# A change to a kernel

A Trainium2 kernel in Tile. Each change is traced through the code before it is run; then its result is given, and at the end why.

## The inputs

From the reference program:

~~~python
kernel_name = 'mk_seq_postln_d1_jaxref_r4_f3922a'
_drawn_inputs = setup_inputs
def setup_inputs(seed: int=0):
    np.random.seed(seed)
    _w = jnp.asarray
    def _L0_attn_setup():
        import jax, jax.numpy as jnp
        import numpy as np
        B, SEQ, EMBED, HEADS = (1, 1024, 1024, 16)
        HEAD_DIM = EMBED // HEADS
        ROT = 64
        MASKED_BIAS = -1000000000.0
        def _rotate_every_two(x):
            x1 = x[..., ::2]
            x2 = x[..., 1::2]
            return jnp.stack((-x2, x1), axis=-1).reshape(x.shape)
        def _apply_rope(x, sin, cos):
            sin = jnp.repeat(sin, 2, axis=-1)[None, :, None, :]
            cos = jnp.repeat(cos, 2, axis=-1)[None, :, None, :]
            return x * cos + _rotate_every_two(x) * sin
        key = jax.random.key(seed)
        ks = jax.random.split(key, 5)
        s = 0.02
        return {'hidden_states': jax.random.normal(ks[0], (B, SEQ, EMBED), jnp.float32), 'w_q': jax.random.normal(ks[1], (EMBED, EMBED), jnp.float32) * s, 'w_k': jax.random.normal(ks[2], (EMBED, EMBED), jnp.float32) * s, 'w_v': jax.random.normal(ks[3], (EMBED, EMBED), jnp.float32) * s, 'w_out': jax.random.normal(ks[4], (EMBED, EMBED), jnp.float32) * s}
    _L0_attn_in = _L0_attn_setup()
    def _L0_ffn_setup():
        import jax, jax.numpy as jnp
        import numpy as np
        key = jax.random.key(seed)
        k1, k2, k3 = jax.random.split(key, 3)
        B, S, D_in, D_out = (4, 512, 1024, 1024)
        x = jax.random.normal(k1, (B, S, D_in), dtype=jnp.float32)
        weight = jax.random.randint(k2, (D_out, D_in), -32, 32, dtype=jnp.int32).astype(jnp.int8)
        scales = (jax.random.uniform(k3, (D_out,), dtype=jnp.float32) * 0.002 + 0.0005).astype(jnp.float16)
        return {'x': x, 'weight': weight, 'scales': scales}
    _L0_ffn_in = _L0_ffn_setup()
    _d = {'L0_attn_hidden_states': _L0_attn_in['hidden_states'], 'L0_attn_w_q': _L0_attn_in['w_q'], 'L0_attn_w_k': _L0_attn_in['w_k'], 'L0_attn_w_v': _L0_attn_in['w_v'], 'L0_attn_w_out': _L0_attn_in['w_out'], 'L0_ffn_weight': _L0_ffn_in['weight'], 'L0_ffn_scales': _L0_ffn_in['scales']}
    _x0 = _d['L0_attn_hidden_states']
    _d['L0_attn_hidden_states'] = jax.random.normal(jax.random.fold_in(jax.random.key(seed), 1), (4, 512, 1024), dtype=_x0.dtype)
    del _x0
    return _d
def setup_inputs(seed=0):
    import zlib
    import numpy as np
    out = dict(_drawn_inputs(seed))
    spreads = {}
    factors = {}
    for name, (base, spread) in spreads.items():
        noise = np.random.default_rng([zlib.crc32(name.encode()), seed]).standard_normal(out[name].shape)
        drawn = base * np.exp(spread * noise) if base else spread * noise
        out[name] = jnp.asarray(drawn.astype(out[name].dtype))
    for name, factor in factors.items():
        out[name] = (out[name] * factor).astype(out[name].dtype)
    return out
~~~

## The kernel

This version passes the check below.

~~~python
from contextlib import ExitStack
import concourse.bass as bass
import concourse.tile as tile
from concourse import mybir
from concourse.bass import ts
from concourse.masks import make_identity
from concourse._compat import with_exitstack
FP = mybir.dt.float32
FR = mybir.dt.float32r
HP = mybir.dt.float16
I8 = mybir.dt.int8
I32 = mybir.dt.int32
AF = mybir.ActivationFunctionType
ALU = mybir.AluOpType
AX = mybir.AxisListType
P = 128
B, S, E, H, D = 4, 512, 1024, 16, 64
NC = E // P
NHP = H // 2
NI = S // P
EPS = 1e-5
SCALE = 0.125
MASKED = -1.0e9 * SCALE
KEPT = 3.4028234e38
ORDER = (1, 6, 2, 5, 3, 7, 4)
WEIGHT = {1: "A11", 2: "A12", 3: "S4", 4: "A22", 5: "S1", 6: "S2", 7: "S3"}
RIGHT = {1: "B11", 2: "B21", 3: "B22", 4: "T4", 5: "T1", 6: "T2", 7: "T3"}
@with_exitstack
def attention_ffn_kernel(
    ctx: ExitStack,
    tc: tile.TileContext,
    xT: bass.AP,
    x: bass.AP,
    wq: bass.AP,
    wk: bass.AP,
    wv: bass.AP,
    wo: bass.AP,
    w8: bass.AP,
    scales: bass.AP,
    cos: bass.AP,
    sin: bass.AP,
    out: bass.AP,
):
    nc = tc.nc
    PSUM = bass.MemoryType.PSUM
    ADD, SUB = ALU.add, ALU.subtract
    const = ctx.enter_context(tc.tile_pool(name="const", bufs=1))
    fixed = ctx.enter_context(tc.tile_pool(name="fixed", bufs=1))
    ao = [tc.dram_tile([P, NHP, S], FP, name=f"ao_{b}") for b in range(B)]
    wqk_s = [[tc.dram_tile([P, 4, 512], FP, name=f"ws_{w}_{m}") for m in range(4)] for w in range(2)]
    wo_s = [tc.dram_tile([P, 4, 512], FP, name=f"wos_{c}") for c in range(4)]
    r1 = fixed.tile([P, 60 * 256], FP, name="r1")
    va_sb = [fixed.tile([P, NHP, S], FP, name=f"va_{b}") for b in range(B)]
    def at(kb, inner):
        return r1[:, kb * 256 : kb * 256 + 4 * inner].rearrange("p (c o) -> p c o", c=4)
    def quarter(t, k, n):
        return t[:, 4 * k : 4 * k + 4, 256 * n : 256 * n + 256]
    def right_sums(R, which=(1, 2, 3, 4), engine=nc.vector):
        for n in which:
            a0, a1 = (("B12", "B11"), ("B22", "T1"), ("B22", "B12"), ("B21", "T2"))[n - 1]
            a0, a1 = R[a0], R[a1]
            if n == 3:
                R["T3"] = R["B12"]
            engine.tensor_tensor(R[f"T{n}"], a0, a1, SUB)
    pjp = ctx.enter_context(tc.tile_pool(name="pj", bufs=2, space=PSUM))
    pds = ExitStack()
    pdp = pds.enter_context(tc.tile_pool(name="pd", bufs=3, space=PSUM))
    pe = ExitStack()
    ident = const.tile([P, P], FP, name="ident")
    mask = const.tile([P, P], FP, name="mask")
    cos_sb = const.tile([P, 2, S], FP, name="cos_sb")
    sin_sb = const.tile([P, 2, S], FP, name="sin_sb")
    eps_sb = const.tile([P, 1], FP, name="eps_sb")
    warm = pjp.tile([P, 512], FP, tag="pj", name="warm")
    nc.vector.memset(sin_sb[:, 0, :], 0.0)
    for _ in range(2):
        nc.tensor.matmul(warm, lhsT=sin_sb[:, 0, :P], rhs=sin_sb[:, 0, :], start=True, stop=True)
    with tc.tile_pool(name="xv", bufs=2) as xvp, tc.tile_pool(name="tv", bufs=1) as tvp, tc.tile_pool(
        name="ws", bufs=1
    ) as wsp:
        VA = {"A11": 0, "S2": 8, "A12": 16, "S4": 24, "S1": 32, "S3": 40, "A22": 48}
        VA = {n: at(kb, 512) for n, kb in VA.items()}
        A21 = VA["S3"]
        rights = {}
        def right_v(b):
            t = xvp.tile([P, NC, S], FP, tag="xv", name=f"xv_{b}")
            R = {f"B{k + 1}{n + 1}": quarter(t, k, n) for k in range(2) for n in range(2)}
            for n in (1, 2, 4):
                R[f"T{n}"] = tvp.tile([P, 4, 256], FP, tag=f"t{n}", name=f"tv{n}_{b}")
            rights[b] = R
            return t, R
        t, R = right_v(0)
        for k, blk in ((0, "A11"), (1, "A12")):
            for c in range(4):
                nc.sync.dma_start(out=t[:, 4 * k + c, :256], in_=xT[0, :, 4 * k + c, :256])
                nc.sync.dma_start(out=VA[blk][:, c, :], in_=wv[:, 4 * k + c, :512])
        nc.sync.dma_start(out=t[:, :, 256:], in_=xT[0, :, :, 256:])
        nc.sync.dma_start(out=VA["A22"], in_=wv[:, 4:, 512:])
        nc.sync.dma_start(out=A21, in_=wv[:, :4, 512:])
        right_sums(R)
        def after_start(t):
            nc.vector.tensor_copy(t, VA["S2"][:1, 3, :1])
        for h in range(2):
            h = slice(2 * h, 2 * h + 2)
            nc.vector.tensor_tensor(VA["S1"][:, h, :], A21[:, h, :], VA["A22"][:, h, :], ADD)
            nc.vector.tensor_tensor(VA["S2"][:, h, :], VA["S1"][:, h, :], VA["A11"][:, h, :], SUB)
        for h in range(2):
            h = slice(2 * h, 2 * h + 2)
            nc.vector.tensor_tensor(VA["S3"][:, h, :], VA["A11"][:, h, :], A21[:, h, :], SUB)
            nc.vector.tensor_tensor(VA["S4"][:, h, :], VA["A12"][:, h, :], VA["S2"][:, h, :], SUB)
        make_identity(nc, ident)
        nc.gpsimd.memset(mask, KEPT)
        nc.gpsimd.affine_select(
            out=mask,
            in_=mask,
            pattern=[[-1, P]],
            compare_op=ALU.is_ge,
            fill=MASKED,
            base=0,
            channel_multiplier=1,
        )
        nc.gpsimd.memset(eps_sb, EPS)
        def values_of(b):
            R = rights.pop(b)
            va = va_sb[b]
            def at_va(h, n):
                return va[:, 4 * h : 4 * h + 4, 256 * n : 256 * n + 256].rearrange(
                    "p h (i d) -> p i h d", i=2
                )
            tiles, sums = {}, {}
            for p in (1, 2, 4, 6, 5, 3, 7) if b == 0 else ORDER:
                first = {2: 1}.get(p, p) if b else p
                if first == p:
                    tiles[p] = pdp.tile([P, 2, 512], FP, tag="d", name=f"pv_{b}_{p}")
                ps = tiles[first]
                for i in range(2):
                    for c in range(4):
                        nc.tensor.matmul(
                            ps[:, i, :],
                            lhsT=R[RIGHT[p]][:, c, ts(i, P)],
                            rhs=VA[WEIGHT[p]][:, c, :],
                            start=(first == p and c == 0),
                            stop=(c == 3),
                            skip_group_check=True,
                        )
                ps4 = ps.rearrange("p i (h d) -> p i h d", h=4)
                if p == 1:
                    sums["U"] = tvp.tile([P, 2, 512], FP, tag="u", name=f"vu_{b}")
                    nc.scalar.copy(sums["U"], ps)
                elif p == 2 and b:
                    nc.scalar.copy(at_va(0, 0), ps4)
                elif p == 2:
                    nc.vector.tensor_add(at_va(0, 0), ps4, sums["U"].rearrange("p i (h d) -> p i h d", h=4))
                elif p == 6:
                    nc.vector.tensor_add(sums["U"], ps, sums["U"])
                elif p == 5:
                    sums["V"] = tvp.tile([P, 2, 512], FP, tag="v", name=f"vv_{b}")
                    nc.vector.tensor_add(sums["V"], ps, sums["U"])
                elif p == 3:
                    nc.vector.tensor_add(at_va(0, 1), ps4, sums["V"].rearrange("p i (h d) -> p i h d", h=4))
                elif p == 7:
                    W = sums["W"] = tvp.tile([P, 2, 512], FP, tag="w", name=f"vw_{b}")
                    nc.vector.tensor_add(W, ps, sums["U"])
                    nc.vector.tensor_add(at_va(1, 1), ps4, sums["V"].rearrange("p i (h d) -> p i h d", h=4))
                    if b == 0:
                        nc.vector.tensor_add(
                            at_va(1, 0), at_va(1, 0), W.rearrange("p i (h d) -> p i h d", h=4)
                        )
                elif b == 0:
                    nc.scalar.copy(at_va(1, 0), ps4)
                else:
                    nc.vector.tensor_add(at_va(1, 0), ps4, sums["W"].rearrange("p i (h d) -> p i h d", h=4))
        def weight_sums(name, blocks, dst):
            w = wsp.tile([P, 4, 512], FP, tag="w", name=f"w_{name}")
            if name == "q0":
                for n in range(4):
                    after_start(w[:1, n, :1])
            for n, blk in enumerate(blocks):
                o = w[:, n, :]
                nc.gpsimd.dma_start(out=o.rearrange("p (c o) -> p c o", o=blk.shape[-1]), in_=blk)
            r = wsp.tile([P, 4, 512], FP, tag="s", name=f"s_{name}")
            for n, a0, a1, op in (
                (0, w[:, 2], w[:, 3], ADD),
                (1, r[:, 0], w[:, 0], SUB),
                (2, w[:, 0], w[:, 2], SUB),
                (3, w[:, 1], r[:, 1], SUB),
            ):
                nc.gpsimd.tensor_tensor(r[:, n], a0, a1, op)
            nc.gpsimd.dma_start(out=dst, in_=r)
        with tc.manual_schedule(engines={mybir.EngineType.PE}):
            for b in range(B):
                if b + 1 < B:
                    t, R = right_v(b + 1)
                    if b == 0:
                        for late in (t, cos_sb, sin_sb):
                            after_start(late[:1, 0, :1])
                    nc.sync.dma_start(out=t, in_=xT[b + 1])
                if b == 0:
                    nc.sync.dma_start(out=cos_sb, in_=cos)
                    nc.sync.dma_start(out=sin_sb, in_=sin)
                values_of(b)
                if b + 1 < B:
                    right_sums(R)
                if b < 2:
                    for m in range(2 * b, 2 * b + 2):
                        for k, w in enumerate((wq, wk)):
                            blocks = [w[2 * m + a][:, 4 * e : 4 * e + 4, :] for a in range(2) for e in range(2)]
                            weight_sums(f"{'qk'[k]}{m}", blocks, wqk_s[k][m])
                elif b == 2:
                    for c in range(4):
                        blocks = [
                            wo[:, 4 * e + c : 4 * e + c + 1, ts(a, 512)] for a in range(2) for e in range(2)
                        ]
                        weight_sums(f"o{c}", blocks, wo_s[c])
    late = ctx.enter_context(tc.tile_pool(name="late", bufs=1))
    xp = ctx.enter_context(tc.tile_pool(name="x", bufs=4))
    NG = B * NI // 2
    rows = [(b * NI + i, b * NI + i + NI // 2) for b in range(B) for i in range(NI // 2)]
    OA = {"A11": 0, "S2": 32, "A12": 40, "S1": 16, "S4": 8, "S3": 48, "A22": 24}
    OA = {n: at(kb, 512) for n, kb in OA.items()}
    x_sb, Bs = {}, {}
    lo_o, hi_o = slice(0, 512), slice(512, E)
    oprod = {}
    def load_ao(b):
        t = va_sb[2 * (b % 2)]
        for h in range(2):
            nc.sync.dma_start(out=t[:, 4 * h : 4 * h + 4, :], in_=ao[b][:, 4 * h : 4 * h + 4, :])
        R = {f"B{k + 1}{n + 1}": quarter(t, k, n) for k in range(2) for n in range(2)}
        flat = va_sb[1].rearrange("p h s -> p (h s)")
        for k, n in enumerate((1, 2, 4)):
            R[f"T{n}"] = flat[:, ts(k, 1024)].rearrange("p (c s) -> p c s", c=4)
        Bs[b] = R
    def load_x(g):
        for t in rows[g]:
            x_sb[t] = xp.tile([P, E], FP, tag="x", name=f"x_{t}")
            nc.sync.dma_start(out=x_sb[t], in_=x[ts(t, P), :])
    def load_wo():
        for p in ORDER:
            n = WEIGHT[p]
            if n[0] == "A":
                a, e = int(n[1]) - 1, int(n[2]) - 1
                nc.sync.dma_start(out=OA[n], in_=wo[:, 4 * e : 4 * e + 4, ts(a, 512)])
            else:
                for c in range(4):
                    nc.sync.dma_start(out=OA[n][:, c, :], in_=wo_s[c][:, int(n[1]) - 1, :])
    def out_product(g, p, c, pool, tag):
        b, i = divmod(g, NI // 2)
        first = {2: 1}.get(p, p)
        if first == p and c == 0:
            oprod[g, p] = pool.tile([P, 512], FP, tag=tag, name=f"y_{g}_{p}")
        ps = oprod[g, first]
        nc.tensor.matmul(
            ps,
            lhsT=Bs[b][RIGHT[p]][:, c, ts(i, P)],
            rhs=OA[WEIGHT[p]][:, c, :],
            start=(first == p and c == 0),
            stop=(c == 3),
            skip_group_check=True,
        )
        if c < 3:
            return
        xa, xb = (x_sb[t] for t in rows[g])
        if p == 1:
            oprod[g, "U"] = late.tile([P, 512], FP, tag="u", name=f"u_{g}")
            nc.scalar.copy(oprod[g, "U"], ps)
        elif p == 2:
            nc.vector.tensor_add(xa[:, lo_o], ps, xa[:, lo_o])
        elif p == 6:
            nc.vector.tensor_add(oprod[g, "U"], ps, oprod[g, "U"])
        elif p == 5:
            V = late.tile([P, 512], FP, tag="v", name=f"v_{g}")
            nc.vector.tensor_add(V, ps, oprod[g, "U"])
            nc.gpsimd.tensor_add(xb[:, lo_o], V, xb[:, lo_o])
            nc.gpsimd.tensor_add(xb[:, hi_o], V, xb[:, hi_o])
        elif p == 3:
            nc.vector.tensor_add(xb[:, lo_o], ps, xb[:, lo_o])
        elif p == 7:
            W = late.tile([P, 512], FP, tag="w", name=f"w_{g}")
            nc.vector.tensor_add(W, ps, oprod[g, "U"])
            nc.vector.tensor_add(xb[:, hi_o], ps, xb[:, hi_o])
            nc.gpsimd.tensor_add(xa[:, hi_o], W, xa[:, hi_o])
            norm(xb, f"a{rows[g][1]}")
        elif p == 4:
            nc.vector.tensor_add(xa[:, hi_o], ps, xa[:, hi_o])
            norm(xa, f"a{rows[g][0]}")
    stp = ctx.enter_context(tc.tile_pool(name="st2", bufs=4))
    def norm(r, name, stats=None):
        if stats is None:
            stats = stp.tile([P, 2, 6], FP, tag="stats", name=f"stats_{name}")
            for n in range(2):
                nc.vector.bn_stats(stats[:, n, :], r[:, ts(n, 512)])
        mv = stp.tile([P, 2], FP, tag="mv", name=f"mv_{name}")
        nc.vector.bn_aggr(mv, stats)
        rstd = stp.tile([P, 1], FP, tag="rstd", name=f"rstd_{name}")
        nc.scalar.activation(rstd, mv[:, 1:2], AF.Sqrt, bias=eps_sb)
        nc.vector.reciprocal(rstd, rstd)
        nc.vector.tensor_scalar(r, r, mv[:, 0:1], rstd, ALU.subtract, ALU.mult)
    swap = [p ^ 1 for p in range(32)]
    GROUPS = [((0, 0), (1, P)), ((2, 0),), ((3, 0),)]
    WIDE = (3 * P, 3 * P, 4 * P)
    NB = 13
    with tc.tile_pool(name="rope", bufs=2) as ropep, tc.tile_pool(name="qk", bufs=2) as qkp, tc.tile_pool(
        name="pr", bufs=1
    ) as prp, tc.tile_pool(name="prT", bufs=1) as prTp, tc.tile_pool(name="st", bufs=3) as st1, tc.tile_pool(
        name="ot", bufs=2
    ) as otp:
        units = [(b, hp) for b in range(B) for hp in range(NHP)]
        NU = len(units)
        NS = NU // 2
        qk, prod, rights, weights, held, first = {}, {}, {}, {}, [], []
        XB = {"B11": 0, "B21": 4, "B22": 12, "T1": 16, "T2": 20, "T4": 24}
        XB = {n: at(kb, 256) for n, kb in XB.items()}
        X3 = [at(8, 256), at(28, 256)]
        def load_blocks(b, *names):
            if b not in rights:
                rights[b] = dict(XB)
                rights[b]["B12"] = X3[b % 2]
            for n in names:
                k, j = int(n[1]) - 1, int(n[2]) - 1
                nc.sync.dma_start(out=rights[b][n], in_=quarter(xT[b], k, j))
        def load_su(s):
            b, m = divmod(s, NS // B)
            for j, p in enumerate(ORDER):
                n = WEIGHT[p]
                for k, w in enumerate((wq, wk)):
                    t = at(32 + 4 * j + 2 * k, P)
                    if n[0] == "A":
                        a, e = int(n[1]) - 1, int(n[2]) - 1
                        nc.sync.dma_start(out=t, in_=w[2 * m + a][:, 4 * e : 4 * e + 4, :])
                    else:
                        src = wqk_s[k][m][:, int(n[1]) - 1, :].rearrange("p (c o) -> p c o", c=4)
                        nc.sync.dma_start(out=t, in_=src)
                    weights[k, p] = t
        def rope(u, raw):
            rot = ropep.tile([P, 2, S], FP, tag="rot", name=f"rot_{u}", bufs=1)
            nc.vector.stream_shuffle(rot, raw, swap)
            nc.vector.tensor_mul(rot, rot, sin_sb)
            held.append(lambda: nc.vector.tensor_mul(raw, raw, cos_sb))
            t = qkp.tile([P, 2, S], FP, tag="qk", name=f"qk_{u}")
            held.append(lambda: nc.vector.tensor_add(t, raw, rot))
            qk[u] = t
        def release():
            while held:
                held.pop(0)()
        def qk_product(s, p, k, c):
            b = s // (NS // B)
            group = {2: 1}.get(p, p)
            if group == p and k == 0 and c == 0:
                prod[s, p] = pjp.tile([P, 2, 256], FP, tag="pj", name=f"pq_{s}_{p}")
            ps = prod[s, group]
            nc.tensor.matmul(
                ps[:, k, :],
                lhsT=weights[k, p][:, c, :],
                rhs=rights[b][RIGHT[p]][:, c, :],
                start=(group == p and k == 0 and c == 0),
                stop=(c == 3),
                skip_group_check=True,
            )
            if k == 0 or c < 3:
                return
            ua, ub = 2 * s, 2 * s + 1
            half = [slice(0, 256), slice(256, 512)]
            if p == 1:
                prod[s, "U"] = late.tile([P, 2, 256], FP, tag="u", name=f"qu_{s}")
                nc.scalar.copy(prod[s, "U"], ps)
            elif p == 2:
                prod[s, "a"] = ropep.tile([P, 2, S], FP, tag="raw", name=f"raw_{ua}")
                nc.scalar.copy(prod[s, "a"][:, :, half[0]], ps)
            elif p == 6:
                nc.vector.tensor_add(prod[s, "U"], ps, prod[s, "U"])
            elif p == 5:
                prod[s, "V"] = late.tile([P, 2, 256], FP, tag="v", name=f"qv_{s}")
                nc.vector.tensor_add(prod[s, "V"], ps, prod[s, "U"])
            elif p == 3:
                nc.vector.tensor_add(prod[s, "a"][:, :, half[1]], ps, prod[s, "V"])
                rope(ua, prod[s, "a"])
            elif p == 7:
                prod[s, "b"] = ropep.tile([P, 2, S], FP, tag="raw", name=f"raw_{ub}")
                release()
                W = prod[s, "W"] = late.tile([P, 2, 256], FP, tag="w", name=f"qw_{s}")
                nc.vector.tensor_add(W, ps, prod[s, "U"])
                nc.vector.tensor_add(prod[s, "b"][:, :, half[1]], ps, prod[s, "V"])
            elif p == 4:
                nc.vector.tensor_add(prod[s, "b"][:, :, half[0]], ps, prod[s, "W"])
                if s:
                    rope(ub, prod[s, "b"])
                else:
                    first.append(lambda: rope(ub, prod[s, "b"]))
        def tickets():
            load_blocks(0, "B12", "B11", "B21", "B22")
            right_sums(rights[0], (1, 2, 3, 4))
            refill = {
                6: lambda b: load_blocks(b, "B12", "B11"),
                5: lambda b: load_blocks(b, "B21"),
                7: lambda b: load_blocks(b, "B22"),
                4: lambda b: right_sums(rights[b], (1,)),
            }
            for s in range(NS):
                yield 0, lambda s=s: load_su(s)
                b, m = divmod(s, NS // B)
                for p in ORDER:
                    if m == NS // B - 1 and b + 1 < B and p in refill:
                        yield 0, lambda f=refill[p], b=b: f(b + 1)
                    if m == 0 and b and p in (2, 5):
                        yield 0, lambda b=b, p=p: right_sums(rights[b], (3 if p == 2 else 4,))
                    for k in range(2):
                        if m == NS // B - 1 and b + 1 < B and p == 4 and k == 1:
                            yield 0, lambda b=b: right_sums(rights[b + 1], (2,))
                        for c in range(4):
                            yield 256, lambda s=s, p=p, k=k, c=c: qk_product(s, p, k, c)
            yield 0, load_wo
            for p in ORDER:
                for c in range(4):
                    yield 512, lambda p=p, c=c: out_product(0, p, c, pjp, "pj")
        stream = tickets()
        def take(columns):
            while columns > 0:
                n, f = next(stream, (None, None))
                if n is None:
                    return
                f()
                columns -= n
        probs, prT, stats, s_ps = {}, {}, {}, {}
        def scores(u):
            nmx = st1.tile([P, 2 * NI], FP, tag="nmx", name=f"nmx_{u}")
            den = st1.tile([P, 2 * NI], FP, tag="den", name=f"den_{u}")
            rden = st1.tile([P, 2 * NI], FP, tag="rden", name=f"rden_{u}")
            stats[u] = nmx, den, rden
            t = qk.pop(u)
            for g, blocks in enumerate(GROUPS):
                ps = pdp.tile([P, 2, 512], FP, tag="d", name=f"s_{u}_{g}")
                s_ps[u, g] = ps
                for i, at in blocks:
                    n = (i + 1) * P
                    for j in range(2):
                        rows = slice(j * D, (j + 1) * D)
                        nc.tensor.matmul(
                            ps[:, j, at : at + n],
                            lhsT=t[rows, 0, ts(i, P)],
                            rhs=t[rows, 1, :n],
                            start=True,
                            stop=True,
                        )
        def maxima(u, g):
            nmx, den, rden = stats[u]
            ps = s_ps[u, g]
            for i, at in GROUPS[g]:
                diag = ps[:, :, at + i * P : at + (i + 1) * P]
                nc.vector.tensor_tensor(diag, diag, mask.unsqueeze(1).to_broadcast([P, 2, P]), ALU.min)
            for i, at in GROUPS[g]:
                n = (i + 1) * P
                nc.vector.tensor_reduce(
                    nmx[:, 2 * i : 2 * i + 2], ps[:, :, at : at + n], AX.X, ALU.max, negate=True
                )
        def softmax(u, g):
            nmx, den, rden = stats[u]
            ps = s_ps.pop((u, g))
            blocks = GROUPS[g]
            pr = prp.tile([P, 2, WIDE[g]], FP, tag=f"pr{g}", name=f"pr_{u}_{g}")
            probs[u, g] = pr
            for i, at in blocks:
                n = (i + 1) * P
                for j in range(2):
                    m = 2 * i + j
                    nc.scalar.activation(
                        pr[:, j, at : at + n],
                        ps[:, j, at : at + n],
                        AF.Exp,
                        bias=nmx[:, m : m + 1],
                        accum_out=den[:, m : m + 1],
                    )
            i0, i1 = blocks[0][0], blocks[-1][0] + 1
            nc.vector.reciprocal(rden[:, 2 * i0 : 2 * i1], den[:, 2 * i0 : 2 * i1])
            for i, at in blocks:
                n = (i + 1) * P
                for j in range(2):
                    m = 2 * i + j
                    p = pr[:, j, at : at + n]
                    nc.gpsimd.tensor_scalar(p, p, rden[:, m : m + 1], 1.0, ALU.mult, ALU.mult)
        def transposes(u, g):
            if g == 0:
                prT[u] = prTp.tile([P, 2, NB, P], FP, tag="prT", name=f"prT_{u}")
            pr = probs.pop((u, g))
            ps = pdp.tile([P, 2, 4, P], FP, tag="d", name=f"t_{u}_{g}")
            for j in range(2):
                for i, at in GROUPS[g]:
                    for kb in range(at // P, at // P + i + 1):
                        nc.tensor.transpose(ps[:, j, kb, :], pr[:, j, ts(kb, P)], ident)
            for n, (i, at) in enumerate(GROUPS[g]):
                dst = prT[u][:, :, 3 * i : 4 * i + 1, :]
                src = ps[:, :, at // P : at // P + i + 1, :]
                if (g + n) % 2 == 0:
                    nc.scalar.copy(dst, src)
                else:
                    nc.vector.tensor_copy(dst, src)
        def attend(u):
            b, hp = units[u]
            ps = pdp.tile([P, 2, 512], FP, tag="d", name=f"o_{u}")[:, 0, :]
            t = prT.pop(u)
            for kb in range(NI):
                for j in range(2):
                    nc.tensor.matmul(
                        ps[j * D : (j + 1) * D, kb * P :],
                        lhsT=va_sb[b][:, hp, kb * P + j * D : kb * P + (j + 1) * D],
                        rhs=t[:, j, 4 * kb : 3 * (NI - 1) + kb + 1 : 3, :],
                        start=(kb == 0),
                        stop=(kb == NI - 1),
                    )
            o = otp.tile([P, S], FP, tag="ot", name=f"ot_{u}")
            nc.scalar.copy(o, ps)
            nc.scalar.dma_start(out=ao[b][:, hp, :], in_=o)
        with tc.manual_schedule(engines={mybir.EngineType.PE, mybir.EngineType.DVE}):
            take(56 * 256)
            for u in range(NU):
                if u:
                    attend(u - 1)
                scores(u)
                if u == NU - 8:
                    load_ao(0)
                    load_x(0)
                    load_x(1)
                maxima(u, 0)
                maxima(u, 1)
                take(4 * 256)
                maxima(u, 2)
                softmax(u, 0)
                softmax(u, 1)
                release()
                softmax(u, 2)
                if u == 0:
                    first.pop()()
                    release()
                take(10 * 256)
                transposes(u, 0)
                take(5 * 256)
                transposes(u, 1)
                if NU - 6 <= u < NU - 2:
                    right_sums(Bs[0], (u - NU + 7,))
                take(4 * 256)
                transposes(u, 2)
                take(5 * 256)
            attend(NU - 1)
            take(56 * 256)
    pds.close()
    with tc.tile_pool(name="w8", bufs=1) as w8p, tc.tile_pool(name="row", bufs=2) as rowp, tc.tile_pool(
        name="ps_x", bufs=2, space=PSUM
    ) as ps_x, tc.tile_pool(name="ps_f", bufs=2, space=PSUM) as ps_f:
        words = va_sb[2].rearrange("p h s -> p (h s)")[:, : NC * E // 4]
        nc.sync.dma_start(out=words.bitcast(I32), in_=w8)
        w8_sb = words.bitcast(I8).rearrange("p (c o) -> p c o", c=NC)
        sc_sb = w8p.tile([P, E], HP, name="sc_sb")
        nc.sync.dma_start(out=sc_sb, in_=scales.partition_broadcast(P))
        sc32 = r1[:, 56 * 256 : 60 * 256]
        nc.gpsimd.tensor_copy(sc32, sc_sb)
        wfv = w8p.tile([P, NC, E], FR, name="wf")
        for c in range(NC):
            nc.vector.tensor_copy(wfv[:, c, :], w8_sb[:, c, :])
        r_flat = va_sb[3].rearrange("p h s -> p (h s)")
        x1T = {}
        def transpose_x1(t):
            hi = rowp.tile([P, NC, P], FR, tag="x1hi", name=f"x1hi_{t}")
            lo = rowp.tile([P, NC, P], FR, tag="x1lo", name=f"x1lo_{t}")
            x1T[t] = hi, lo
            for n in range(2):
                ps = ps_x.tile([P, 4, P], FP, tag="xT", name=f"xT_{t}_{n}")
                for c in range(4):
                    nc.tensor.transpose(ps[:, c, :], x_sb[t][:, ts(4 * n + c, P)], ident)
                cs = slice(4 * n, 4 * n + 4)
                nc.scalar.copy(hi[:, cs, :], ps)
                nc.vector.tensor_tensor(lo[:, cs, :], ps, hi[:, cs, :], ALU.subtract)
        def ffn(t, last=False):
            hi, lo = x1T.pop(t)
            r = r_flat[:, ts(t % 4, E)]
            x1 = x_sb.pop(t)
            stats = stp.tile([P, 2, 6], FP, tag="stats", name=f"stats_f{t}")
            for n in range(2):
                o = ts(n, 512)
                ps = ps_f.tile([P, 512], FP, tag="f", name=f"f_{t}_{n}")
                for c in range(NC):
                    for part in (hi, lo):
                        nc.tensor.matmul(
                            ps,
                            lhsT=part[:, c, :],
                            rhs=wfv[:, c, o],
                            start=(c == 0 and part is hi),
                            stop=(c == NC - 1 and part is lo),
                        )
                nc.vector.tensor_mul(r[:, o], ps, sc32[:, o])
                (nc.vector if last else nc.gpsimd).tensor_add(r[:, o], r[:, o], x1[:, o])
                nc.vector.bn_stats(stats[:, n, :], r[:, o])
            norm(r, f"f{t}", stats)
            (nc.sync if last else nc.gpsimd).dma_start(out=out[ts(t, P), :], in_=r)
        def part(g, ps):
            if g < NG:
                for p in ps:
                    for c in range(4):
                        out_product(g, p, c, pjp, "pj")
        with tc.manual_schedule(engines={mybir.EngineType.PE}):
            for g in range(NG):
                ta, tb = rows[g]
                if g % 2 == 0 and g // 2 + 1 < B:
                    load_ao(g // 2 + 1)
                if g:
                    ffn(rows[g - 1][0])
                    if g + 1 < NG:
                        load_x(g + 1)
                part(g + 1, (1, 6))
                transpose_x1(tb)
                part(g + 1, (2,))
                if g == NG - 1:
                    transpose_x1(ta)
                ffn(tb)
                part(g + 1, (5,))
                if g < NG - 1:
                    transpose_x1(ta)
                part(g + 1, (3, 7, 4))
                if g % 2 == 0 and g // 2 + 1 < B:
                    right_sums(Bs[g // 2 + 1])
            ffn(rows[NG - 1][0], last=True)
def kernel(
    L0_attn_hidden_states, L0_attn_w_q, L0_attn_w_k, L0_attn_w_v, L0_attn_w_out, L0_ffn_weight, L0_ffn_scales
):
    import numpy as np
    import concourse.bacc as bacc
    from concourse.bass_utils import run_bass_kernel_spmd
    def pairs(w):
        w = np.asarray(w).reshape(NHP, P, NC, P)
        return np.ascontiguousarray(w.transpose(0, 3, 2, 1))
    def rows(w):
        w = np.asarray(w).reshape(E, NC, P)
        return np.ascontiguousarray(w.transpose(2, 1, 0))
    x = np.asarray(L0_attn_hidden_states)
    inv_freq = np.float32(1.0) / np.float32(10000.0) ** (np.arange(0, D, 2, dtype=np.float32) / np.float32(D))
    angle = (np.arange(S, dtype=np.float32)[:, None] * inv_freq[None, :]).astype(np.float32)
    angle = np.tile(np.repeat(angle.T, 2, axis=0), (2, 1))
    sign = np.where(np.arange(P) % 2 == 0, -1.0, 1.0).astype(np.float32)[:, None]
    scale = np.array([SCALE, 1.0], dtype=np.float32)[None, :, None]
    arrays = {
        "xT": np.ascontiguousarray(x.reshape(B, S, NC, P).transpose(0, 3, 2, 1)),
        "x": np.ascontiguousarray(x.reshape(B * S, E)),
        "wq": pairs(L0_attn_w_q),
        "wk": pairs(L0_attn_w_k),
        "wv": rows(L0_attn_w_v),
        "wo": rows(L0_attn_w_out),
        "w8": rows(L0_ffn_weight).reshape(P, NC * E).view(np.int32),
        "scales": np.ascontiguousarray(np.asarray(L0_ffn_scales).reshape(1, E)),
        "cos": np.ascontiguousarray(np.cos(angle)[:, None, :] * scale),
        "sin": np.ascontiguousarray((np.sin(angle) * sign)[:, None, :] * scale),
    }
    nc = bacc.Bacc("TRN2", target_bir_lowering=False, num_devices=1)
    args = [
        nc.dram_tensor(f"in_{name}", a.shape, mybir.dt.from_np(a.dtype), kind="ExternalInput").ap()
        for name, a in arrays.items()
    ]
    args.append(nc.dram_tensor("out_0", (B * S, E), FP, kind="ExternalOutput").ap())
    with tile.TileContext(nc) as tc:
        attention_ffn_kernel(tc, *args)
    r = run_bass_kernel_spmd(nc, [{f"in_{k}": a for k, a in arrays.items()}], core_ids=[0])
    return np.asarray(r.results[0]["out_0"]).reshape(B, S, E)
~~~

## The check

Each version is built for the chip and then run in the instruction-level simulator with its race detector on. The run must end, and the outputs must be finite and agree with the reference within bounds. A version can fail by a data race, a semaphore race, a deadlock, NaN or inf, wrong values, a read of memory that it has not written, or a refusal by the build. The simulator fills memory that was never written with NaN and refuses most reads of bytes that still belong to an earlier tile. Tile gives a tile its slot at its first write; tiles of one tag take their slots in the order in which the code first writes them, while other ready work may be reordered; a deadlock over slots is found when the kernel is built.

## Change 1, to the kernel above

~~~diff
--- before.py
+++ after.py
@@ -73,8 +73,7 @@
     eps_sb = const.tile([P, 1], FP, name="eps_sb")
     warm = pjp.tile([P, 512], FP, tag="pj", name="warm")
     nc.vector.memset(sin_sb[:, 0, :], 0.0)
-    for _ in range(2):
-        nc.tensor.matmul(warm, lhsT=sin_sb[:, 0, :P], rhs=sin_sb[:, 0, :], start=True, stop=True)
+    nc.tensor.matmul(warm, lhsT=sin_sb[:, 0, :P], rhs=sin_sb[:, 0, :], start=True, stop=True)
     with tc.tile_pool(name="xv", bufs=2) as xvp, tc.tile_pool(name="tv", bufs=1) as tvp, tc.tile_pool(
         name="ws", bufs=1
     ) as wsp:
@@ -92,7 +91,7 @@
         t, R = right_v(0)
         for k, blk in ((0, "A11"), (1, "A12")):
             for c in range(4):
-                nc.sync.dma_start(out=t[:, 4 * k + c, :256], in_=xT[0, :, 4 * k + c, :256])
+                nc.scalar.dma_start(out=t[:, 4 * k + c, :256], in_=xT[0, :, 4 * k + c, :256])
                 nc.sync.dma_start(out=VA[blk][:, c, :], in_=wv[:, 4 * k + c, :512])
         nc.sync.dma_start(out=t[:, :, 256:], in_=xT[0, :, :, 256:])
         nc.sync.dma_start(out=VA["A22"], in_=wv[:, 4:, 512:])
@@ -150,8 +149,10 @@
                 elif p == 2 and b:
                     nc.scalar.copy(at_va(0, 0), ps4)
                 elif p == 2:
-                    nc.vector.tensor_add(at_va(0, 0), ps4, sums["U"].rearrange("p i (h d) -> p i h d", h=4))
+                    P2 = ps4
                 elif p == 6:
+                    if b == 0:
+                        nc.vector.tensor_add(at_va(0, 0), P2, sums["U"].rearrange("p i (h d) -> p i h d", h=4))
                     nc.vector.tensor_add(sums["U"], ps, sums["U"])
                 elif p == 5:
                     sums["V"] = tvp.tile([P, 2, 512], FP, tag="v", name=f"vv_{b}")
@@ -376,16 +377,18 @@
                 rope(ua, prod[s, "a"])
             elif p == 7:
                 prod[s, "b"] = ropep.tile([P, 2, S], FP, tag="raw", name=f"raw_{ub}")
-                release()
                 W = prod[s, "W"] = late.tile([P, 2, 256], FP, tag="w", name=f"qw_{s}")
                 nc.vector.tensor_add(W, ps, prod[s, "U"])
                 nc.vector.tensor_add(prod[s, "b"][:, :, half[1]], ps, prod[s, "V"])
             elif p == 4:
                 nc.vector.tensor_add(prod[s, "b"][:, :, half[0]], ps, prod[s, "W"])
-                if s:
+                b, m = divmod(s + 1, NS // B)
+                if m and s:
                     rope(ub, prod[s, "b"])
                 else:
                     first.append(lambda: rope(ub, prod[s, "b"]))
+                if m == 0 and b < B:
+                    right_sums(rights[b], (2, 3))
         def tickets():
             load_blocks(0, "B12", "B11", "B21", "B22")
             right_sums(rights[0], (1, 2, 3, 4))
@@ -401,11 +404,7 @@
                 for p in ORDER:
                     if m == NS // B - 1 and b + 1 < B and p in refill:
                         yield 0, lambda f=refill[p], b=b: f(b + 1)
-                    if m == 0 and b and p in (2, 5):
-                        yield 0, lambda b=b, p=p: right_sums(rights[b], (3 if p == 2 else 4,))
                     for k in range(2):
-                        if m == NS // B - 1 and b + 1 < B and p == 4 and k == 1:
-                            yield 0, lambda b=b: right_sums(rights[b + 1], (2,))
                         for c in range(4):
                             yield 256, lambda s=s, p=p, k=k, c=c: qk_product(s, p, k, c)
             yield 0, load_wo
@@ -525,17 +524,18 @@
                 maxima(u, 2)
                 softmax(u, 0)
                 softmax(u, 1)
-                release()
                 softmax(u, 2)
-                if u == 0:
-                    first.pop()()
-                    release()
+                if u % NHP == NHP - 2 and u + 2 < NU:
+                    right_sums(rights[u // NHP + 1], (4,))
                 take(10 * 256)
                 transposes(u, 0)
                 take(5 * 256)
                 transposes(u, 1)
-                if NU - 6 <= u < NU - 2:
-                    right_sums(Bs[0], (u - NU + 7,))
+                while first:
+                    first.pop()()
+                release()
+                if u in (NU - 6, NU - 4):
+                    right_sums(Bs[0], (1, 2) if u == NU - 6 else (3, 4))
                 take(4 * 256)
                 transposes(u, 2)
                 take(5 * 256)
~~~

### Trace

1. Hunks in order.
 - Warm-up: one matmul into `warm` instead of two; tag "pj", PSUM.
 - Eight loads of `t[:, 4k+c, :256]` move from the `nc.sync` queue to the `nc.scalar` queue; tag "xv".
 - `values_of`, b = 0: the add into `at_va(0, 0)` moves from p == 2 to p == 6, through the new name `P2`; tag "d", 3 slots.
 - `qk_product`: `release()` goes from p == 7. At p == 4 the deferral condition changes, and `right_sums(rights[b], (2, 3))` is added. Tags "rot" (1 slot), "raw" (2), "qk" (2).
 - `tickets`: the zero-cost right sums for T3/T4 and T2 go.
 - Main loop: `release()` after `softmax(u, 1)` goes, as does the `u == 0` block. T4 sums are added at `u % NHP == NHP - 2`. `first` and `held` are drained after `transposes(u, 1)`. The sums of `Bs[0]` are paired.

2. Warm-up. `warm` is written once with `start=True, stop=True` and never read; its lhsT and rhs come from the memset `sin_sb[:, 0, :]`. Closes.

3. Loads. The Scalar queue may issue a plain HWDGE DMA, as the Trainium skill states in its DMA page. Source and destination slices are unchanged, and Tile puts the semaphore in front of the readers (matmuls and `right_sums`). Issue order between the two queues is therefore not relied upon. Closes.

4. `P2`. The b = 0 order is 1, 2, 4, 6, 5, 3, 7. Tiles for 1, 2 and 4 take the three "d" slots. Tile 6 can take the slot of 1, whose only reader is `nc.scalar.copy(sums["U"], ps)`, already emitted. Tile 5 can take the slot of 2, read by the add now emitted at p == 6, before tile 5 is first written. The add reads U before `tensor_add(sums["U"], ps, sums["U"])` changes it, so `at_va(0, 0)` is still P1 + P2. `P2` is bound on the p == 2 trip of the same call. One PSUM input, one SBUF input. Closes by the order of these two adds.

5. Right sums. T3 is written in place over B12, and at the batch boundary the code computes (2, 3) after the last p == 4 product of the old batch. Order for s = 7: `divmod(8, 8)` gives b = 1, m = 0. B12 sits in `X3[1]`, loaded before p == 6 of s = 7. T1 is computed before p == 4, so T2 = B22 − T1 has its operand. T2's buffer was last read at p == 6 of s = 7 (`RIGHT[6]` is "B21", `RIGHT[7]` is "T3", `RIGHT[5]` is "T1"). By that table T2 is in fact read at p == 6, since `RIGHT[6]` is "T2".

6. Correction to step 5: `RIGHT = {1: "B11", 2: "B21", 3: "B22", 4: "T4", 5: "T1", 6: "T2", 7: "T3"}`. T2 is read at p == 6 and T4 at p == 4. Does the T4 sum overwrite too early? It is emitted at u = 6, 14, 22. Before u = 6 the initial 56 tickets and 6 × 28 = 168 more are consumed, plus 4 inside u = 6: 228 = 4 × 56 + 4, so the stream is inside s = 4. At that point `rights[u // NHP + 1]` is `rights[1]`, which `load_blocks` first creates in s = 7.

7. Check of the constant in step 6: NHP = H // 2 = 8, NS = 16, and NS // B = 4, so a batch is s = 0..3, not 8 values. Then the boundary is s = 3, with `divmod(4, 4)` = (1, 0). At u = 6 the stream has just started s = 4, so `rights[1]` exists, created at p == 6 of s = 3. T4 = B21 − T2 follows the T2 from the (2, 3) call and the last T4 read at the end of s = 3. At u = 30 the guard `u + 2 < NU` stops it. For s = 15, b = 4 fails `b < B`. T3 at p == 7 of s = 4 is long after its sum. Closes.

8. Rope and release at the start. `rope` emits the shuffle and the sine product, and puts two lambdas in `held`: `raw * cos` and the add that is the only writer of the "qk" tile. One s is 7 × 2 × 4 = 56 tickets of 256 columns, so the first `take(56 * 256)` runs exactly s = 0. Products end at tickets 8 (p1), 16 (p6), 24 (p2), 32 (p5), 40 (p3), 48 (p7), 56 (p4).
 - Ticket 40: `rope(ua, ...)` for unit 0 emits rot_0 and holds the pair.
 - Ticket 48: the `release()` that ran the pair is gone.
 - Ticket 56: m = 1 and s = 0, so the deferred rope of unit 1 goes into `first`.
 Nothing else in this take calls `release`.

9. What meets `scores(0)`? It comes next, with `t = qk.pop(0)` and matmuls on `t[rows, 0, ts(i, P)]`. `qk[0]` exists because `rope` set it, but the add that writes qk_0 is still in `held`. The first surviving `release()` follows `transposes(0, 1)`. So the matmuls of unit 0 are emitted ahead of the only write of their operand, and the tile has no slot when they come.

10. Is the "rot" slot also hit at u = 0? After 4 + 10 + 5 = 19 tickets `first.pop()()` runs `rope(1)` before `release()`. On Vector, held to code order by `manual_schedule`, the sequence is: shuffle into rot_1, sine product, then `raw * cos` of unit 0, then qk_0 = raw + rot_0. "rot" has `bufs=1`. Rot_1's first write needs rot_0's release, and rot_0's last reader is that later add on the same engine. This is a closed cycle on every schedule, and a slot cycle is found at build.

11. Later trips. s = 1 ends p3 at ticket 40, inside u = 1's take from 32 to 42, and releases at 47. Unit 3's rope comes at 56 and releases at ticket 19 of the next unit, before `scores(3)`. At s = 3 the rope of unit 7 is deferred to u = 6, with `held` empty since ticket 47. The steady state closes; only s = 0 is broken.

12. `Bs[0]` sums at u = 26 and 28: `load_ao(0)` at u = 24 fills the operands, and the pairs (1, 2), then (3, 4), keep T1 before T2 and T2 before T4. `out_product` starts after all 16 s. Closes.

13. Weighing. Two faults share one cause, the removed `release()` at p == 7. The slot cycle on "rot" stands at build on every schedule. The read of qk_0 before its write could be reported as an unwritten read. The forecast is a deadlock found while the kernel is built, with the unwritten read as the alternative.

Verdict before the run: it deadlocks (chance of passing: 3 in 100).

### Result

The version deadlocked.

~~~text
DeadlockException: Deadlock detected!
Tile x_4_5318 (needed by I-5319, InstDMACopy from kernel.py::237) is waiting for a slot of tag 'x' of pool 'x' (bufs=4); all of that tag's slots are held by x_0_4023, x_1_4027, x_2_4025, x_3_4029.
Tile rot_1_849 (needed by I-850, InstStreamShuffle from kernel.py::337) is waiting for a slot of tag 'rot' of pool 'rope' (bufs=1); all of that tag's slots are held by rot_0_722.
Tile raw_2_872 (needed by I-873, InstTensorCopy from kernel.py::369) is waiting for a slot of tag 'raw' of pool 'rope' (bufs=2); all of that tag's slots are held by raw_0_699, raw_1_735.
If the tiles on a line above must be live at the same time, raise bufs= for their tag or give some of them another tag.
  line 656, in kernel: with tile.TileContext(nc) as tc:
~~~

## Trying a fix

Step 10 found it: `rot_1_849`, needed by the shuffle `I-850`, waits for `rot_0_722`. `raw_2_872` waits for `raw_0_699` and `raw_1_735`, which the same blockage keeps; the `x_4_5318` line is likely a later consequence. A repair must release unit 0 before `scores(0)`.

~~~diff
--- before.py
+++ after.py
@@ -511,4 +511,5 @@
         with tc.manual_schedule(engines={mybir.EngineType.PE, mybir.EngineType.DVE}):
             take(56 * 256)
+            release()
             for u in range(NU):
                 if u:
~~~

After the first take, `held` has only unit 0's pair. Its release writes qk_0 before `scores(0)` and ends the uses of rot_0 and raw_0 before rot_1. Unit 1 stays deferred. Later releases fall at tickets 47 and 19, with "rot", "raw" and "qk" slots free in time. No tile is added. The remaining risk is a fault that the deadlock hid, perhaps in the moved right sums; their order appears sound. Chance of passing: 88 in 100.

The patched version passed the check.

The pass confirms that the `release()` after the first take closes the slot cycle and that no hidden fault fails the check; the patched version was not run on a chip. The patch cures the fault for the check. It gives up the deferral for unit 0 alone, whose write of `qk_0` has to precede `scores(0)` anyway. Ending the slot cycle by itself asks only for a flush before `first.pop()()`. No hunk was tested alone.

## Why change 1 failed

With `bufs=1`, the last reader of one "rot" tile has to be emitted before the next tile's first write when both are Vector work, which `manual_schedule` keeps in code order. The rule comes from the code and the slot message.

Before the change, `release()` at p == 7 protected these lines: it emitted unit 0's pair within the first take, ahead of unit 1's rope and of `scores(0)`. For the slot alone, the `release()` after `softmax(u, 1)` was a second guard: at u = 0 it came before `first.pop()()`. The slot cycle needed both calls to go; the late write of `qk_0` needed only the one at p == 7 to go.

On a chip. The build stops while the instructions are being ordered, so no program exists and nothing reaches a chip.

The trace in hindsight. Steps 8 and 10 decided it, and both hold.

False, though corrected on the page: step 5, "For s = 7: `divmod(8, 8)`" (NS // B is 4, so s = 3 and `divmod(4, 4)`) and "`RIGHT[6]` is "B21"" (it is "T2"); step 6, "first creates in s = 7" (s = 3).

False and not corrected on the page: step 13, "Two faults share one cause, the removed `release()` at p == 7". With the `release()` after `softmax(u, 1)` kept, `held` would have been empty before the rope of unit 1, and this slot cycle would not have arisen.

Step 9's read of `qk_0` before its write is visible in the code, but the message names no qk tile, so how it would be reported is not shown. The patched version does not have it. Its pass shows no fault, in the simulator, from `P2`, the moved right sums or the Scalar-queue loads in this combination.

To carry over. When a flush of deferred work is removed or moved, replay the first unit: check that, on an engine held to code order, each deferred last reader of a tile is still emitted before the first write of the later tile that needs its slot (with one slot, the next tile of that tag), and that the deferred write still precedes its first reader.
